# A change to a kernel

A Trainium2 kernel in raw Bass. Each change is traced through the code before it is run; then its result is given, and at the end why.

## The inputs

From the reference program:

~~~python
kernel_name = 'mk_xattn_ffn_d4_seqx_r4_09db22'
~~~

The reference program's inputs, by name, type and shape:

~~~text
x: float32 [4, 512, 256]
ctx_1024: float32 [4, 64, 256]
L0_xattn_Wq: float32 [256, 256]
L0_xattn_bq: float32 [256]
L0_xattn_Wkv: float32 [256, 512]
L0_xattn_bkv: float32 [512]
L0_xattn_Wo: float32 [256, 256]
L0_xattn_bo: float32 [256]
L0_ffn_router_w: float32 [256, 8]
L0_ffn_gate_proj: float32 [8, 256, 704]
L0_ffn_up_proj: float32 [8, 256, 704]
L0_ffn_down_proj: float32 [8, 704, 256]
L1_xattn_fm_w: float32 [16, 16]
L1_xattn_fm_b: float32 [16]
L1_xattn_fc_w: float32 [256, 512]
L1_xattn_fc_b: float32 [256]
L1_ffn_w_ln1: float32 [256]
L1_ffn_w_ln2: float32 [256]
L1_ffn_W_kvd: float32 [256, 64]
L1_ffn_W_qd: float32 [256, 64]
L1_ffn_W_ku: float32 [64, 128]
L1_ffn_W_qu: float32 [64, 128]
L1_ffn_W_vu: float32 [64, 256]
L1_ffn_W_ropeq: float32 [64, 128]
L1_ffn_W_ropek: float32 [256, 128]
L1_ffn_W_o: float32 [256, 256]
L1_ffn_Wg_s: float32 [256, 256]
L1_ffn_Wu_s: float32 [256, 256]
L1_ffn_Wd_s: float32 [256, 256]
L1_ffn_Wg_r: float32 [7, 256, 256]
L1_ffn_Wu_r: float32 [7, 256, 256]
L1_ffn_Wd_r: float32 [7, 256, 256]
L1_ffn_W_router: float32 [256, 7]
L1_ffn_routing_bias: float32 [7]
L2_ffn_w_gate: float32 [704, 256]
L2_ffn_w_up: float32 [704, 256]
L2_ffn_w_down: float32 [256, 704]
L3_xattn_w_q: float32 [256, 256]
L3_xattn_b_q: float32 [256]
L3_xattn_w_k: float32 [256, 256]
L3_xattn_b_k: float32 [256]
L3_xattn_w_v: float32 [256, 256]
L3_xattn_b_v: float32 [256]
L3_xattn_w_o: float32 [256, 256]
L3_xattn_b_o: float32 [256]
L3_ffn_Wg: float32 [256, 8]
L3_ffn_W1: float32 [8, 256, 512]
L3_ffn_W2: float32 [8, 256, 512]
L3_ffn_W3: float32 [8, 512, 256]
~~~

## The kernel

This version passes the check below. Parts that the changes do not touch are left out, as marked.

~~~python
from contextlib import ExitStack
import numpy as np
import concourse.bass as bass
from concourse import mybir
ALU = mybir.AluOpType
ACT = mybir.ActivationFunctionType
F32 = mybir.dt.float32
BF16 = mybir.dt.bfloat16
I32 = mybir.dt.int32
U32 = mybir.dt.uint32
AX_X = mybir.AxisListType.X
P = 128
B, S, D = 4, 512, 256
T = B * S // P
TB = S // P
KC = D // P
L = 64
H, HD = 16, 16
HC = H // KC
SCALE = HD ** -0.5
LAT = 64
HH = HD // 2
# ... lines 23 to 30 left out
def _constants():
    p = np.arange(P)
    parts = {
# ... lines 34 to 37 left out
        "head8": (p[:, None] // HD == np.arange(HC)[None, :]),
        "head4": (p[:, None] % (P // 2) // HD == np.arange(HC // 2)[None, :]),
        "parity": (p[:, None] // L == np.arange(2)[None, :]),
# ... lines 41 to 47 left out
        "iota64": np.tile(np.arange(L), (P, 1)),
# ... lines 49 to 55 left out
    for k, v in parts.items():
        CONST[k] = (at, at + v.shape[1])
        at += v.shape[1]
# ... lines 59 to 74 left out
def bcast(ap, axis, n):
    ap = ap.unsqueeze(axis)
    shape = list(ap.shape)
    shape[axis] = n
    return ap.broadcast_to(shape)
# ... lines 80 to 83 left out
def build(nc, ctx, ins, out):
    def sb(name, shape, dt=F32):
        return ctx.enter_context(nc.sbuf_tensor(name, shape, dt))
    consts = sb("consts", [P, ins["consts"].shape[1]])
# ... lines 88 to 94 left out
    ctx_tok = sb("ctx_tok", [L, B, D])
    ctxT = sb("ctxT", [P, KC, B, L])
    ctxT2 = sb("ctxT2", [P, KC, B, 2, L])
# ... lines 98 to 151 left out
    with ExitStack() as st:
# ... lines 153 to 156 left out
        tp = st.enter_context(nc.psum_tensor("ctx_tp", [P, KC, B * L], F32))
        ctx_load = st.enter_context(nc.sbuf_tensor("ctx_load", [P, B * L // P, D], F32))
        with nc.Block() as block:
            FIRST = 7
            @block.sync
            def _(sp):
# ... lines 163 to 170 left out
                for dst, src in loads[0:first_loads]:
                    sp.dma_start(dst, src).then_inc(weights_loaded[0], 16)
            @block.vector
            def _(dve):
                dve.wait_ge(loaded, 16 * FIRST)
                nc.vector.tensor_tensor(w.fm[:].rearrange("p (h d) -> p h d", d=HD), bcast(fm_rows[:], 1, HC),
                                        bcast(const("head8"), 2, HD), ALU.mult).then_inc(made, 1)
                nc.vector.tensor_copy(ident_h[:], ident).then_inc(prep, 1)
                nc.vector.tensor_copy(causal_h[:], const("causal")).then_inc(prep, 1)
                nc.vector.tensor_copy(before_h[:], const("before")).then_inc(prep, 1)
                nc.vector.tensor_copy(ones_h[:], ones).then_inc(prep, 1)
                dve.wait_ge(made, 1)
                for half, sign in ((slice(0, P // 2), 1.0), (slice(P // 2, P), -1.0)):
                    for u in range(2):
                        nc.vector.tensor_scalar(w.fm_signs[:, u, half], w.fm[:, u * P // 2:(u + 1) * P // 2], sign, None, ALU.mult)
                    nc.vector.tensor_scalar(w.fmb_signs[half, :], w.fmb[half, :], sign, None, ALU.mult).then_inc(prep, 1)
                dve.wait_ge(tr_done, 1)
                nc.vector.tensor_copy(ctxT[:].rearrange("p k b l -> p k (b l)"), tp[:]).then_inc(prep, 1)
                for k in range(KC):
                    nc.vector.tensor_copy(ctxT2[:, k], bcast(tp[:, k, :].rearrange("p (b l) -> p b l", b=B), 2, 2))\
                        .then_inc(prep, 1)
            @block.tensor
            def _(pe):
                pe.wait_ge(loaded, 16 * FIRST)
                for t in range(B * L // P):
# ... lines 196 to 198 left out
    def normalise(tag, x, xn, rms_weight=None, router=None, stats=None, stats_of_xn=None, arriving=None):
        with ExitStack() as st:
# ... lines 201 to 213 left out
            with nc.Block() as block:
# ... lines 215 to 219 left out
                def _(dve):
# ... lines 221 to 225 left out
                    nc.vector.tensor_tensor(dif[:], st6[:, :, 1], st6[:, :, 4], ALU.subtract).then_inc(step, 1)
# ... lines 227 to 245 left out
                    nc.vector.reciprocal(rstd[:], root[:]).then_inc(step, 1)
                    dve.wait_ge(step, 9 if rms_weight is None else 11)
                    for t in range(T):
                        if rms_weight is None:
                            nc.vector.tensor_scalar(xn[:, t, :], x[:, t, :], mean[:, t:t + 1], rstd[:, t:t + 1],
                                                    ALU.subtract, ALU.mult).then_inc(xn_ready, 1)
# ... lines 252 to 264 left out
                def _(act):
# ... lines 266 to 268 left out
                    for t in range(T if stats_of_xn is None else 0):
                        act.wait_ge(turned, t + 1)
                        nc.scalar.copy(xnT[:, :, t * P:(t + 1) * P], tp[t % 4][:]).then_inc(copied, 1)
# ... lines 272 to 298 left out
    def cross_attention(tag, wq, wk, wv, wo, bq, bk, bv, bo, features=False, loads=()):
        SG = 2 if features else 1
        VD = HD * SG
        OC = H * VD // P
        PAIRS = H // 2
        QC, HQ = KC * SG, HC // SG
        with ExitStack() as st:
            sem = Semaphores(nc, st, tag)
            tmp = lambda n, s: st.enter_context(nc.sbuf_tensor(f"{tag}_{n}", s, F32))
# ... lines 308 to 314 stand in the diff
            tmp_p = lambda n, s: prep.enter_context(nc.sbuf_tensor(f"{tag}_{n}", s, F32))
            kT, vt, vz = tmp_p("kT", [P, QC, B, L]), tmp_p("vt", [P, B, H, VD]), tmp_p("vz", [P, B, D])
            k_made, k_done, k_spread, v_made, v_done, v_exp, v_spread = (sem(n) for n in (
                "kmade", "kdone", "kspread", "vmade", "vdone", "vexp", "vspread"))
            with nc.Block() as block:
                @block.tensor
                def _(pe):
                    for g in range(QC):
                        if features:
                            last = nc.tensor.matmul(ob[g // 2][:, g % 2 * B * L:(g % 2 + 1) * B * L], w.fm_signs[:, g % 2, :],
# ... lines 325 to 327 left out
                                last = nc.tensor.matmul(qb[:, 2 * g:2 * g + 2, :], wk[:, k, g * P:(g + 1) * P],
                                                        ctxT[:, k].rearrange("p b l -> p (b l)"),
                                                        start=(k == 0), stop=(k == KC - 1))
                    last.then_inc(k_made, 1)
# ... lines 332 to 338 stand in the diff
                                last = nc.tensor.matmul(dst, lhs, wv[:, k, :], start=(k == 0), stop=(k == KC - 1))
                        last.then_inc(v_made, 1)
                @block.scalar
                def _(act):
                    if features:
                        act.wait_ge(k_made, 1)
                        for c in range(KC):
                            nc.scalar.activation(kT[:, 2 * c:2 * c + 2].rearrange("p g b l -> p (g b l)"), ob[c][:], ACT.Exp,
                                                 bias=w.fmb_signs[:, 0:1]).then_inc(k_done, 1)
                        for b in range(B):
                            act.wait_ge(v_done, b + 1)
                            for s in range(SG):
# ... lines 351 to 354 left out
                def _(pool):
                    nc.gpsimd.tensor_tensor(x[:], x[:], bcast(bo[:], 1, T), ALU.add)
                @block.vector
                def _(dve):
                    if not features:
                        dve.wait_ge(k_made, 1)
                        for c in range(KC):
                            nc.vector.tensor_scalar(kT[:, c].rearrange("p b l -> p (b l)"),
                                                    qb[:, 2 * c:2 * c + 2, :].rearrange("p a t -> p (a t)"),
# ... lines 364 to 370 stand in the diff
                                                    bcast(w.fmb_row[:], 1, H), ALU.add).then_inc(v_done, 1)
                        else:
                            nc.vector.tensor_tensor(vt[:, b].rearrange("p h d -> p (h d)"), src, bv[:],
                                                    ALU.add).then_inc(v_done, 1)
                    dve.wait_ge(k_done, KC)
                    for b in range(B):
                        for g in range(QC):
                            key = bcast(kT[:, g, b, :], 1, HQ)
                            mask = bcast(const("head4" if features else "head8"), 2, L)
                            nc.vector.tensor_tensor(kd[:, b, g], key, mask, ALU.mult).then_inc(k_spread, 1)
                    if features:
                        dve.wait_ge(k_spread, B * QC)
                        nc.vector.tensor_scalar(kd[:].rearrange("p b g h l -> p (b g h l)"),
                                                kd[:].rearrange("p b g h l -> p (b g h l)"), D ** -0.5, None,
                                                ALU.mult).then_inc(k_spread, 1)
                        dve.wait_ge(v_exp, SG * B)
                    else:
                        dve.wait_ge(v_done, B)
                    for b in range(B):
                        nc.vector.tensor_tensor(vd[:, b], vt[:, b].rearrange("p (r a) d -> p r a d", a=2),
                                                bcast(bcast(const("parity"), 1, PAIRS), 3, VD), ALU.mult)\
                            .then_inc(v_spread, 1)
            prep.close()
            qT = tmp("qT", [P, 2, QC, P])
            pr = [tmp(f"pr{j}", [P, H, L]) for j in range(2)]
            pT, ho, hoT = tmp("pT", [P, PAIRS, P]), tmp("ho", [P, H, VD]), tmp("hoT", [P, OC, P])
            mx, sm = tmp("mx", [P, H]), tmp("sm", [P, H])
            rs = [tmp(f"rs{j}", [P, H]) for j in range(2)]
            q_made, q_done, sc_made, max_done, less_done, exp_done, sum_done, rec_done, pt_made, pt_half, o_made, \
                o_done, ot_made, ot_done, y_made, added = (sem(n) for n in (
                    "q", "qd", "sc", "max", "less", "exp", "sum", "rec", "pt", "ptd", "o", "od", "ot", "otd", "y", "added"))
            PAIR = T // 2
            Q_OPS = 1 if features else KC
            with nc.Block() as block:
                if loads:
                    @block.sync
                    def _(sp):
                        for dst, src in loads:
                            sp.dma_start(dst, src).then_inc(weights_loaded[1], 16)
                        sp.wait_ge(weights_loaded[1], 16 * len(loads))
                @block.tensor
                def _(pe):
                    def queries(t):
                        for g in range(QC):
                            if features:
# ... lines 416 to 418 left out
                                for k in range(KC):
                                    last = nc.tensor.matmul(qb[:, g, :], wq[:, k, g * P:(g + 1) * P],
                                                            xnT[:, k, bass.ts(t, P)], start=(k == 0), stop=(k == KC - 1))
                        last.then_inc(q_made, 1)
# ... lines 423 to 430 stand in the diff
                        for c in range(OC):
                            last = nc.tensor.transpose(ob[j][:, c * P:(c + 1) * P],
                                                       ho[:].rearrange("p h d -> p (h d)")[:, c * P:(c + 1) * P], ident)
# ... lines 434 to 441 stand in the diff
                    def project(t):
                        pe.wait_ge(ot_done, t + 1)
                        if positive(t):
                            pe.wait_ge(added, t)
                        for c in range(OC):
                            last = nc.tensor.matmul(yb[:], hoT[:, c, :], wo[:, c, :], start=(c == 0), stop=(c == OC - 1))
                        last.then_inc(y_made, 1)
# ... lines 449 to 456 stand in the diff
                        t = i * 2
                        scores(t + 1, 1, i >> 1)
                        if not first:
                            turn_outputs(t - 1, 1)
                        turn_probs(t, 0)
                        if not last_pair:
                            queries(t + 2)
                        if not first:
                            project(t - 1)
                        values(t, 0, i >> 1)
                        if not last_pair:
                            scores(t + 2, 0, within((i + 1) >> 1, B))
                        turn_outputs(t, 0)
                        turn_probs(t + 1, 1)
                        if not last_pair:
                            queries(t + 3)
                        project(t)
                        values(t + 1, 1, i >> 1)
                    queries(0)
# ... lines 476 to 483 stand in the diff
                @block.scalar
                def _(act):
                    def queries(t, j):
                        act.wait_ge(q_made, t + 1)
                        if features:
                            nc.scalar.activation(qT[:, j], qb[:], ACT.Exp, bias=w.fmb_signs[:, 0:1]).then_inc(q_done, 1)
                        else:
                            for c in range(KC):
                                nc.scalar.activation(qT[:, j, c, :], qb[:, c, :], ACT.Identity, bias=bq[:, c:c + 1])\
                                    .then_inc(q_done, 1)
                    def exponentials(t, j):
                        act.wait_ge(less_done, t + 1)
                        nc.scalar.activation(pr[j][:], pr[j][:], ACT.Exp).then_inc(exp_done, 1)
                    def copy_outputs(t, j):
                        act.wait_ge(ot_made, t + 1)
                        nc.scalar.copy(hoT[:].rearrange("p c q -> p (c q)"), ob[j][:]).then_inc(ot_done, 1)
# ... lines 500 to 507 stand in the diff
                            copy_outputs(t - 1, 1)
                        copy_probs(t, 0)
                        if not last_pair:
                            queries(t + 2, 0)
                        exponentials(t + 1, 1)
                        copy_outputs(t, 0)
                        copy_probs(t + 1, 1)
                        if not last_pair:
                            queries(t + 3, 1)
                            exponentials(t + 2, 0)
# ... lines 518 to 521 left out
                    body(0, first=True)
                    with act.Fori(1, PAIR - 1) as i:
                        body(i)
                    body(PAIR - 1, last_pair=True)
                    copy_outputs(T - 1, 1)
# ... lines 527 to 542 stand in the diff
                        nc.vector.tensor_tensor(ho[:], ob[j][:].rearrange("p (h d) -> p h d", d=VD),
                                                bcast(rs[j][:], 2, VD), ALU.mult).then_inc(o_done, 1)
                    def add(t):
                        dve.wait_ge(y_made, t + 1)
                        nc.vector.tensor_tensor(x[:, t, :], yb[:], x[:, t, :], ALU.add).then_inc(added, 1)
# ... lines 548 to 550 left out
                    def body(i, first=False, last_pair=False):
                        t = i * 2
                        if not first:
                            divide(t - 1, 1)
                            statistics(t - 2)
                        sums(t, 0)
                        less_maximum(t + 1, 1)
                        if not first:
                            add(t - 1)
                        divide(t, 0)
                        if not first:
                            statistics(t - 1)
                        sums(t + 1, 1)
                        if not last_pair:
                            less_maximum(t + 2, 0)
                        add(t)
                    less_maximum(0, 0)
                    body(0, first=True)
                    with dve.Fori(1, PAIR - 1) as i:
                        body(i)
                    body(PAIR - 1, last_pair=True)
# ... lines 572 to 575 left out
    def latent_attention(tag, x):
# ... lines 577 to 579 left out
        with ExitStack() as st:
            sem = Semaphores(nc, st, tag)
            tmp = lambda n, s: st.enter_context(nc.sbuf_tensor(f"{tag}_{n}", s, F32))
            ps = lambda n, s: st.enter_context(nc.psum_tensor(f"{tag}_{n}", s, F32))
            stack = [st.enter_context(nc.sbuf_tensor(f"{tag}_stack_{n}", [P, 2 * HC, S], BF16)) for n in "kq"]
# ... lines 585 to 587 left out
            def load_stacks(sp, o):
                for n, order in enumerate((K_PARTS, Q_PARTS)):
                    for g, part in enumerate(order):
                        sp.dma_start(stack[n][g * HD:(g + 1) * HD, (o % 2) * HC:(o % 2 + 1) * HC, :],
                                     parts[n, part, o // KC, :, o % KC * HC:(o % KC + 1) * HC, :]).then_inc(stack_in, 16)
# ... lines 593 to 596 left out
            with nc.Block() as block:
                @block.vector
                def _(dve):
                    half = HH * H // 2
                    for dst, src in ((qr[:], w.ropeq[:]), *((kr[:, k, :], w.ropek[:, k, :]) for k in range(KC))):
                        nc.vector.tensor_scalar(dst[:, 0:half], src[:, half:], -1.0, None, ALU.mult)
                        nc.vector.tensor_copy(dst[:, half:], src[:, 0:half])
            with ExitStack() as s2:
                sem2 = Semaphores(nc, s2, f"{tag}p")
                ps2 = lambda n, s: s2.enter_context(nc.psum_tensor(f"{tag}p_{n}", s, F32))
                tmp2 = lambda n, s: s2.enter_context(nc.sbuf_tensor(f"{tag}p_{n}", s, F32))
# ... lines 608 to 615 left out
                pa, pr_ = [ps2(f"pa{n}", [P, S]) for n in range(2)], [ps2(f"pr{n}", [P, S]) for n in range(2)]
# ... lines 617 to 621 left out
                with nc.Block() as block:
                    @block.tensor
                    def _(pe):
# ... lines 625 to 656 left out
                        with pe.Fori(1, B) as b:
# ... lines 658 to 660 left out
                    def _(act):
                        with act.Fori(0, B) as b:
                            for n in range(2):
                                act.wait_ge(lat_made, b * 2 + n + 1)
                                nc.scalar.copy(lat[n][:], lp[n][0:LAT, :]).then_inc(lat_done, 1)
                            act.wait_ge(v_made, b + 1)
                            nc.scalar.copy(va[:, bass.ts(b, TB), :, :].rearrange("p t h d -> p t (h d)"), vp[:])\
                                .then_inc(v_done, 1)
                    @block.vector
                    def _(dve):
# ... lines 671 to 679 left out
                        def split_parts(b, kind):
# ... lines 681 to 691 left out
                            for n in range(2):
                                dve.wait_ge(split_step, o * 6 + 1 + n)
                                dve.wait_ge(split_done[n], o + 1)
                                nc.vector.scalar_tensor_tensor(rest[n], source[n][:], (1.0, SCALE)[n], part(n, 0),
                                                               ALU.mult, ALU.subtract).then_inc(split_step, 1)
# ... lines 697 to 699 left out
                            for n in range(2):
                                dve.wait_ge(split_step, o * 6 + 5 + n)
                                nc.vector.tensor_tensor(part(n, 2), rest[n], part(n, 1), ALU.subtract)\
# ... lines 703 to 705 left out
                        with dve.Fori(0, B) as b:
# ... lines 707 to 710 left out
                    def _(pool):
                        with pool.Fori(0, B) as b:
# ... lines 713 to 737 left out
            assert T * D == TB * HC * P
            with ExitStack() as s2:
                sem2 = Semaphores(nc, s2, f"{tag}a")
                ps2 = lambda n, s: s2.enter_context(nc.psum_tensor(f"{tag}a_{n}", s, F32))
                tmp2 = lambda n, s: s2.enter_context(nc.sbuf_tensor(f"{tag}a_{n}", s, F32))
                of_query = [slice(q * (q + 1) // 2 * P, (q + 1) * (q + 2) // 2 * P) for q in range(TB)]
                BLOCKS = TB * (TB + 1) // 2
# ... lines 745 to 747 left out
                pr, pT = tmp2("pr", [P, 2, BLOCKS * P]), tmp2("pT", [P, 2, BLOCKS, P])
                sc = [ps2(f"sc{q}", [P, S]) for q in range(TB)]
                GROUPS = [[0], [1], [2, 3]]
                tp = [ps2(f"tp{n}", [P, TB, P]) for n in range(len(GROUPS))]
                ob = ps2("ob", [P, S])
                sc_made, max_done, exp_done, rec_done, scaled, t_made, even_copied, odd_copied, cleared, v_laid, v_used, \
                    y_copied = (sem2(n) for n in (
                        "sc", "max", "exp", "rec", "scaled", "t", "tce", "tco", "clr", "vl", "vu", "y"))
                HEADS, CHUNKS = B * H, B * KC
                with nc.Block() as block:
                    @block.sync
                    def _(sp):
                        for o in range(1, CHUNKS):
                            if o >= 2:
                                sp.wait_ge(sc_made, (o - 1) * HC * TB)
# ... lines 763 to 765 left out
                    def _(dve):
                        def maxima(n):
                            for m, q in enumerate(reversed(range(TB))):
                                dve.wait_ge(sc_made, n * TB + m + 1)
                                nc.vector.tensor_reduce(nm[:, q:q + 1], sc[q][:, 0:(q + 1) * P], AX_X, ALU.max,
                                                        negate=True).then_inc(max_done, 1)
                        def invert(n):
                            for m, q in enumerate(reversed(range(TB))):
                                dve.wait_ge(exp_done, n * TB + m + 1)
                                nc.vector.reciprocal(rc[:, n & 1, q:q + 1], sums[:, n & 1, q:q + 1]).then_inc(rec_done, 1)
                        def copy(n):
                            dve.wait_ge(v_used, n + 1)
                            for g in (2, 1):
                                dve.wait_ge(t_made, n * 3 + 3 - g)
                                at = key_at[GROUPS[g][0]]
                                last = nc.vector.tensor_copy(pT[:, n & 1, at:at + 3, :], tp[g][:, 0:3, :])
                            last.then_inc(odd_copied, 1)
# ... lines 783 to 785 left out
                        with dve.Fori(0, HEADS - 1) as n:
                            maxima(n + 1)
                            invert(n + 1)
                            copy(n)
                        copy(HEADS - 1)
                    @block.scalar
                    def _(act):
                        def probabilities(n):
                            for m, q in enumerate(reversed(range(TB))):
                                act.wait_ge(max_done, n * TB + m + 1)
                                nc.scalar.activation(pr[:, n & 1, of_query[q]], sc[q][:, 0:(q + 1) * P], ACT.Exp,
                                                     bias=nm[:, q:q + 1], accum_out=sums[:, n & 1, q:q + 1]).then_inc(exp_done, 1)
                        def copy(n):
                            act.wait_ge(v_used, n + 1)
                            act.wait_ge(t_made, n * 3 + 3)
                            nc.scalar.copy(pT[:, n & 1, 0:TB, :], tp[0][:]).then_inc(even_copied, 1)
                        def step(n):
                            act.wait_ge(t_made, n * 3)
                            probabilities(n + 1)
                            copy(n)
                        def copy_outputs(o, at):
                            act.wait_ge(v_used, o * HC + HC + 2)
                            nc.scalar.copy(yT[:, at[0], at[1]], ob[:]).then_inc(y_copied, 1)
# ... lines 809 to 811 left out
                        copy(0)
                        with act.Fori(0, CHUNKS - 1) as o:
                            with act.Fori(0, HC) as h:
                                step(o * HC + h + 1)
                            copy_outputs(o, (o & 1, bass.ts(o >> 1, S)))
                        for n in range((CHUNKS - 1) * HC + 1, HEADS - 1):
                            step(n)
                        copy(HEADS - 1)
                        copy_outputs(CHUNKS - 1, (KC - 1, slice((B - 1) * S, B * S)))
                    @block.gpsimd
                    def _(pool):
                        def scale(n):
                            for m, q in enumerate(reversed(range(TB))):
                                pool.wait_ge(rec_done, n * TB + m + 1)
                                of = pr[:, n & 1, of_query[q]].unsqueeze(1)
                                nc.gpsimd.tensor_tensor(of, of, bcast(rc[:, n & 1, q:q + 1], 2, (q + 1) * P), ALU.mult)\
                                    .then_inc(scaled, 1)
                        def lay_values(o, h):
                            nc.gpsimd.tensor_copy(vz[:, :, bass.ds(h * (P + HD), HD)],
                                                  va[:, bass.ts(within(o >> 1, B), TB), within((o & 1) * HC + h, H), :])\
# ... lines 832 to 836 left out
                        for h in range(HC):
                            nc.gpsimd.tensor_copy(vz[:, :, h * (P + HD):h * (P + HD) + HD], va[:, 0:TB, h, :]).then_inc(v_laid, 1)
                        with pool.Fori(0, CHUNKS - 1) as o:
                            with pool.Fori(0, HC) as h:
                                n = o * HC + h
# ... lines 842 to 844 left out
                        for n in range((CHUNKS - 1) * HC + 2, HEADS):
                            scale(n)
                    @block.tensor
                    def _(pe):
                        def scores(n):
# ... lines 850 to 852 left out
                            for m, q in enumerate(reversed(range(TB))):
                                if positive(n):
                                    pe.wait_ge(exp_done, (n - 1) * TB + m + 1)
                                nc.tensor.matmul(sc[q][:, 0:(q + 1) * P], of_head(1)[:, q * P:(q + 1) * P],
                                                 of_head(0)[:, 0:(q + 1) * P], start=True, stop=False)
                                nc.tensor.matmul(sc[q][:, q * P:(q + 1) * P], ident_h[:], causal_h[:], start=False,
                                                 stop=True).then_inc(sc_made, 1)
                        def turn(n, odd):
                            for m, q in enumerate(reversed(range(TB))):
                                pe.wait_ge(scaled, n * TB + m + 1)
                                for k in reversed(range(q + 1)):
# ... lines 864 to 867 left out
                                    last = nc.tensor.transpose(tp[g][:, q - k + (TB - 2 if k == TB - 1 else 0), :],
                                                               pr[:, odd, at:at + P], ident)
# ... lines 870 to 990 left out
    def shared_expert(tag, w_gate, w_up, w_down, F, into):
        FC = F // P
        with ExitStack() as st:
            sem = Semaphores(nc, st, tag)
            tmp = lambda n, s: st.enter_context(nc.sbuf_tensor(f"{tag}_{n}", s, F32))
            ps = lambda n, s: st.enter_context(nc.psum_tensor(f"{tag}_{n}", s, F32))
# ... lines 997 to 1001 left out
            with nc.Block() as block:
                @block.sync
                def _(sp):
                    for dst, src in ((wg, w_gate), (wu, w_up), (wd, w_down)):
                        sp.dma_start(dst[:], src.rearrange("(k p) n -> p k n", p=P)).then_inc(loaded, 16)
# ... lines 1007 to 1068 left out
    def route(tag, lp, E, wt, slot, owner, token, bias, x, outer):
        NB = ROUTED
        with ExitStack() as st:
            sem = Semaphores(nc, st, f"{tag}r")
            tmp = lambda n, s, dt=F32: st.enter_context(nc.sbuf_tensor(f"{tag}r_{n}", s, dt))
            ps = lambda n, s: st.enter_context(nc.psum_tensor(f"{tag}r_{n}", s, F32))
# ... lines 1075 to 1092 left out
            lg_done, prob_done, max_done, idx_done, step, ranked, counted, weighed = (sem(n) for n in (
                "lgd", "prob", "max", "idx", "step", "rank", "count", "wt"))
            with nc.Block() as block:
# ... lines 1096 to 1134 left out
                def _(dve):
                    if E < NE:
                        nc.vector.memset(lg[:], NEG).then_inc(lg_done, 1)
                    if bias is not None:
                        nc.vector.tensor_tensor(lb[:, :, 0:E], lp[:, :, 0:E], bcast(bias[:], 1, T), ALU.add).then_inc(lg_done, 1)
# ... lines 1140 to 1143 left out
                    for t in range(T):
                        nc.vector.max(m8[:, t, :], lg[:, t, :]).then_inc(max_done, 1)
                    for t in range(T):
                        dve.wait_ge(max_done, t + 1)
# ... lines 1148 to 1156 left out
                    if bias is None:
                        nc.vector.tensor_tensor(diff[:], m8[:, :, 0], m8[:, :, 1], ALU.subtract).then_inc(weighed, 1)
                    else:
                        nc.vector.tensor_tensor(diff[:], m8[:, :, 0], m8[:, :, 1], ALU.add).then_inc(weighed, 1)
                        dve.wait_ge(weighed, 1)
                        nc.vector.reciprocal(tot[:], diff[:]).then_inc(weighed, 1)
# ... lines 1163 to 1168 left out
                    nc.vector.tensor_tensor(over[:], bcast(cnt[:], 2, T), bcast(const("full"), 1, NE), ALU.is_gt).then_inc(step, 1)
                    dve.wait_ge(step, 6)
                    nc.vector.tensor_reduce(nb[:], over[:], AX_X, ALU.add).then_inc(step, 1)
# ... lines 1172 to 1175 left out
                    nc.vector.tensor_reduce(first[:], part[:], AX_X, ALU.add).then_inc(step, 2)
# ... lines 1177 to 1183 left out
                    nc.vector.tensor_tensor(past[:, 0:NB, 0:E - 1], bcast(const("iotab")[:, 0:NB], 2, E - 1),
                                            bcast(first[:, 1:E], 1, NB), ALU.is_ge).then_inc(step, 1)
                    dve.wait_ge(step, 13)
                    for k in range(TOP):
                        nc.vector.tensor_reduce(sf[k][:], pick[k][:], AX_X, ALU.add).then_inc(step, 1)
                    dve.wait_ge(step, 14)
                    nc.vector.tensor_reduce(own[:, 0:NB], past[:, 0:NB, 0:E - 1], AX_X, ALU.add).then_inc(step, 1)
# ... lines 1191 to 1225 left out
    def blocks(tag, w_gate, w_up, w_down, F, NB, experts_n, owner, token):
# ... lines 1227 to 1232 left out
        with ExitStack() as st:
            sem = Semaphores(nc, st, f"{tag}b")
            tmp = lambda n, s: st.enter_context(nc.sbuf_tensor(f"{tag}b_{n}", s, F32))
            ps = lambda n, s: st.enter_context(nc.psum_tensor(f"{tag}b_{n}", s, F32))
# ... lines 1237 to 1254 left out
            with nc.Block() as block:
# ... lines 1256 to 1319 left out
                def _(pe):
# ... lines 1321 to 1349 left out
                    def body(i, last_block=False):
                        for j in (1, 0):
                            n = i * 2 + 2 - j
                            gate(n, j, i + 2 - j)
                            if not (last_block and j == 0):
                                turn_rows(n + 1, 1 - j, i + 2)
                            up_product(n, j)
                            down(n - 1, 1 - j, i + 1)
# ... lines 1358 to 1379 left out
                def _(dve):
# ... lines 1381 to 1398 left out
                    def body(i, last_block=False):
                        for j in (1, 0):
                            n = i * 2 + 2 - j
                            if not (last_block and j == 0):
                                copy_rows(n + 1, 1 - j)
                            hidden(n, j)
                            copy_out(n - 1, 1 - j, i)
# ... lines 1406 to 1410 left out
    def nearest_context(tag):
        with ExitStack() as st:
            sem = Semaphores(nc, st, tag)
            tmp = lambda n, s, dt=F32: st.enter_context(nc.sbuf_tensor(f"{tag}_{n}", s, dt))
            ps = lambda n, s: st.enter_context(nc.psum_tensor(f"{tag}_{n}", s, F32))
# ... lines 1416 to 1428 left out
            with nc.Block() as block:
                @block.scalar
                def _(act):
# ... lines 1432 to 1434 left out
                    for t in range(T):
# ... lines 1436 to 1439 left out
                        if t == TB:
                            act.wait_ge(c_turned, 1)
                            nc.scalar.copy(cnT[:], cp[:]).then_inc(c_copied, 1)
                    act.wait_ge(squared, T)
                    nc.scalar.activation(rt[:], ss[:], ACT.Sqrt).then_inc(rooted, 1)
                    for b in range(B):
                        act.wait_ge(hot_turned, b + 1)
                        nc.scalar.copy(ohT[b][:], tp[b % 2][:]).then_inc(hot_copied, 1)
                @block.vector
                def _(dve):
# ... lines 1450 to 1452 left out
                    nc.vector.tensor_reduce(ssc[:], sqc[:], AX_X, ALU.add).then_inc(summed, 1)
# ... lines 1454 to 1456 left out
                    nc.vector.reciprocal(ric[:], rtc[:]).then_inc(step, 1)
                    dve.wait_ge(step, B + 2)
                    nc.vector.tensor_tensor(cn[:], ctx_tok[:], bcast(ric[:], 2, D), ALU.mult).then_inc(step, 1)
# ... lines 1460 to 1462 left out
                    nc.vector.reciprocal(ri[:], rt[:]).then_inc(step, 1)
# ... lines 1464 to 1470 left out
                    for b in range(B):
# ... lines 1472 to 1476 left out
                        for t in range(b * TB, (b + 1) * TB):
                            nc.vector.max(m8[:, t, :], sim[:, t, :]).then_inc(max_done, 1)
                        for t in range(b * TB, (b + 1) * TB):
                            dve.wait_ge(max_done, t + 1)
# ... lines 1481 to 1524 left out
    def quantise(dve, jobs, done, base):
# ... lines 1526 to 1528 left out
        for dst, src, n, (am, sc, rc, a, mg), result, before in jobs:
# ... lines 1530 to 1533 left out
        for am, sc, rc, a, mg, src, dst, result, before in parts:
            nc.vector.tensor_reduce(am, src, AX_X, ALU.max, apply_absolute_value=True).then_inc(done, 1)
        for j, (am, sc, rc, a, mg, src, dst, result, before) in enumerate(parts):
            after(j, 1)
            nc.vector.tensor_scalar(rc, am, SIXTH_UP, 1e-12, ALU.mult, ALU.max).then_inc(done, 1)
        for am, sc, rc, a, mg, src, dst, result, before in parts:
            if before is not None and positive(before):
                dve.wait_ge(result, before)
            nc.vector.tensor_scalar(sc, am, SIXTH, 1e-12, ALU.mult, ALU.max).then_inc(done, 1)
        for j, (am, sc, rc, a, mg, src, dst, result, before) in enumerate(parts):
            after(j, 2)
            nc.vector.reciprocal(rc, rc).then_inc(done, 1)
        for j, (am, sc, rc, a, mg, src, dst, result, before) in enumerate(parts):
            after(j, 4)
            nc.vector.tensor_tensor(v3(a), src, bcast(rc, 2, FP4_BLOCK), ALU.mult).then_inc(done, 1)
        for j, (am, sc, rc, a, mg, src, dst, result, before) in enumerate(parts):
            after(j, 5)
            nc.vector.tensor_scalar(mg.bitcast(U32), a.bitcast(U32), EXPONENT, None, ALU.bitwise_and).then_inc(done, 1)
        for j, (am, sc, rc, a, mg, src, dst, result, before) in enumerate(parts):
            after(j, 6)
            nc.vector.tensor_scalar(mg, mg, 1.0, HALVES_OF_ONE, ALU.max, ALU.mult).then_inc(done, 1)
        for j, (am, sc, rc, a, mg, src, dst, result, before) in enumerate(parts):
            after(j, 7)
            nc.vector.tensor_tensor(a, a, mg, ALU.add).then_inc(done, 1)
        for j, (am, sc, rc, a, mg, src, dst, result, before) in enumerate(parts):
            after(j, 8)
            nc.vector.tensor_tensor(a, a, mg, ALU.subtract).then_inc(done, 1)
        for j, (am, sc, rc, a, mg, src, dst, result, before) in enumerate(parts):
            if before is None:
                after(j, 9)
                nc.vector.tensor_tensor(dst, v3(a), bcast(sc, 2, FP4_BLOCK), ALU.mult).then_inc(result, 1)
    def scale_rounded(pool, job, steps, count, free):
        dst, src, n, (am, sc, rc, a, mg), result, before = job
# ... lines 1567 to 1570 left out
        nc.gpsimd.tensor_tensor(v3(dst), v3(a[:, 0:n]), bcast(sc[:, 0:n // FP4_BLOCK], 2, FP4_BLOCK), ALU.mult).then_inc(result, 1)
    def quantise_buffers(tmp, n):
        return [tmp(f"q{n}_{k}", [P, n if k > 2 else n // FP4_BLOCK]) for k in range(5)]
    class Fp4Weights:
# ... lines 1575 to 1638 left out
        def copy(self, act):
            for n, (m, parts, dst) in enumerate(self.stage_jobs()):
                act.wait_ge(self.turned, n + 1)
                nc.scalar.copy(dst, self.tp[n % 2][0:dst.shape[0], 0:dst.shape[1]]).then_inc(self.copied, 1)
    def fp4_feed_forward(tag, F, weights):
# ... lines 1644 to 1646 left out
        with ExitStack() as st:
            sem = Semaphores(nc, st, tag)
            tmp = lambda n, s: st.enter_context(nc.sbuf_tensor(f"{tag}_{n}", s, F32))
            ps = lambda n, s: st.enter_context(nc.psum_tensor(f"{tag}_{n}", s, F32))
# ... lines 1651 to 1665 left out
            with nc.Block() as block:
# ... lines 1667 to 1710 left out
                def _(act):
                    def copy_rows(n):
# ... lines 1713 to 1715 left out
                        nc.scalar.copy(xT[:], xp[:]).then_inc(x_copied, 1)
# ... lines 1717 to 1856 left out
~~~

## The check

Each version is built for the chip and then run in the instruction-level simulator with its race detector on. The run must end, and the outputs must be finite and agree with the reference within bounds. A version can fail by a data race, a semaphore race, a deadlock, NaN or inf, wrong values, a read of memory that it has not written, or a refusal by the build. The simulator fills memory that was never written with NaN and refuses most reads of bytes that still belong to an earlier tile.

## Change 1, to the kernel above

~~~diff
--- before.py
+++ after.py
@@ -308,7 +308,18 @@
             ps = lambda n, s: st.enter_context(nc.psum_tensor(f"{tag}_{n}", s, F32))
             kd = tmp("kd", [P, B, QC, HQ, L])
             vd = tmp("vd", [P, B, PAIRS, 2, VD])
-            sc = [ps(f"sc{j}", [P, KC, HC * L]) for j in range(2)]
+            ROWS = 1 if features else 4
+            RP = P // ROWS
+            if features:
+                sc = [ps(f"sc{j}", [P, KC, HC * L]) for j in range(2)]
+                natural = list(range(PAIRS))
+                v_of = lambda b: sc[b // 2][:, b % 2, 0:D]
+            else:
+                banks = ps("sc", [P, ROWS, 2, KC * 2 * L])
+                sc = [banks[:, :, j, :] for j in range(2)]
+                natural = [s % KC * ROWS + s // KC for s in range(PAIRS)]
+                v_of = lambda b: banks[:, b, 0, :]
+            SB = sc[0].shape[1]
             ob = [ps(f"ob{j}", [P, H * VD]) for j in range(2)]
             qb, yb = ps("qb", [P, 4, P]), ps("yb", [P, D])
             prep = st.enter_context(ExitStack())
@@ -332,7 +343,7 @@
                     for b in range(B):
                         for k in range(KC):
                             lhs = ctxT2[:, k, b].rearrange("p a l -> p (a l)")
-                            dst = sc[b // 2][:, b % 2, 0:D]
+                            dst = v_of(b)
                             if features:
                                 last = nc.tensor.matmul(dst[:, k * P:(k + 1) * P], lhs, w.fm[:], start=True, stop=True)
                             else:
@@ -364,7 +375,7 @@
                                                     bk[:, c:c + 1], SCALE, ALU.add, ALU.mult).then_inc(k_done, 1)
                     for b in range(B):
                         dve.wait_ge(v_made, b + 1)
-                        src = sc[b // 2][:, b % 2, 0:D]
+                        src = v_of(b)
                         if features:
                             nc.vector.tensor_tensor(vz[:, b, :].rearrange("p (h d) -> p h d", d=HD),
                                                     src.rearrange("p (h d) -> p h d", d=HD),
@@ -423,8 +434,15 @@
                     def scores(t, j, b):
                         pe.wait_ge(q_done, (t + 1) * Q_OPS)
                         for g in range(QC):
-                            last = nc.tensor.matmul(sc[j][:, g // SG, g % SG * HQ * L:(g % SG + 1) * HQ * L], qT[:, j, g, :],
-                                                    kd[:, b, g].rearrange("p h l -> p (h l)"), start=True, stop=True)
+                            if features:
+                                last = nc.tensor.matmul(sc[j][:, g // SG, g % SG * HQ * L:(g % SG + 1) * HQ * L], qT[:, j, g, :],
+                                                        kd[:, b, g].rearrange("p h l -> p (h l)"), start=True, stop=True)
+                                continue
+                            for r in range(ROWS):
+                                of = slice(r * RP, (r + 1) * RP)
+                                last = nc.tensor.matmul(sc[j][:, r, g * 2 * L:(g + 1) * 2 * L], qT[of, j, g, :],
+                                                        kd[of, b, g, 2 * r:2 * r + 2].rearrange("p h l -> p (h l)"),
+                                                        start=True, stop=True)
                         last.then_inc(sc_made, 1)
                     def turn_outputs(t, j):
                         pe.wait_ge(o_done, t + 1)
@@ -434,8 +452,9 @@
                         last.then_inc(ot_made, 1)
                     def turn_probs(t, j):
                         pe.wait_ge(exp_done, t + 1)
+                        per = PAIRS // SB
                         for r in range(PAIRS):
-                            last = nc.tensor.transpose(sc[j][:, r // 4, (r % 4) * P:(r % 4 + 1) * P],
+                            last = nc.tensor.transpose(sc[j][:, r // per, (r % per) * P:(r % per + 1) * P],
                                                        pr[j][:, 2 * r:2 * r + 2, :].rearrange("p h l -> p (h l)"), ident)
                             if r % 4 == 3:
                                 last.then_inc(pt_made, 1)
@@ -449,8 +468,9 @@
                     def values(t, j, b):
                         for half in range(2):
                             pe.wait_ge(pt_half, t * 2 + half + 1)
-                            for r in range(half * 4, half * 4 + 4):
-                                last = nc.tensor.matmul(ob[j][:, r * 2 * VD:(r + 1) * 2 * VD], pT[:, r, :],
+                            for s in range(half * 4, half * 4 + 4):
+                                r = natural[s]
+                                last = nc.tensor.matmul(ob[j][:, r * 2 * VD:(r + 1) * 2 * VD], pT[:, s, :],
                                                         vd[:, b, r].rearrange("p a d -> p (a d)"), start=True, stop=True)
                         last.then_inc(o_made, 1)
                     def body(i, first=False, last_pair=False):
@@ -476,8 +496,12 @@
                     scores(0, 0, 0)
                     queries(1)
                     body(0, first=True)
-                    with pe.Fori(1, PAIR - 1) as i:
-                        body(i)
+                    if features:
+                        with pe.Fori(1, PAIR - 1) as i:
+                            body(i)
+                    else:
+                        for i in range(1, PAIR - 1):
+                            body(i)
                     body(PAIR - 1, last_pair=True)
                     turn_outputs(T - 1, 1)
                     project(T - 1)
@@ -500,8 +524,8 @@
                     def copy_probs(t, j):
                         for half in range(2):
                             act.wait_ge(pt_made, t * 2 + half + 1)
-                            nc.scalar.copy(pT[:, 4 * half:4 * half + 4, :].rearrange("p r q -> p (r q)"), sc[j][:, half, :])\
-                                .then_inc(pt_half, 1)
+                            nc.scalar.copy(pT[:, 4 * half:4 * half + 4, :].rearrange("p (c r) q -> p c (r q)", c=SB // 2),
+                                           sc[j][:, half * SB // 2:(half + 1) * SB // 2, :]).then_inc(pt_half, 1)
                     def body(i, first=False, last_pair=False):
                         t = i * 2
                         if not first:
@@ -527,16 +551,22 @@
                 @block.vector
                 def _(dve):
                     def less_maximum(t, j):
-                        s3 = sc[j][:].rearrange("p c (h l) -> p (c h) l", l=L)
+                        s4 = sc[j].rearrange("p c (h l) -> p c h l", l=L)
+                        m3 = mx[:].rearrange("p (c h) -> p c h", c=SB)
                         dve.wait_ge(sc_made, t + 1)
-                        nc.vector.tensor_reduce(mx[:], s3, AX_X, ALU.max).then_inc(max_done, 1)
+                        nc.vector.tensor_reduce(m3, s4, AX_X, ALU.max).then_inc(max_done, 1)
                         dve.wait_ge(max_done, t + 1)
-                        nc.vector.tensor_tensor(pr[j][:], s3, bcast(mx[:], 2, L), ALU.subtract).then_inc(less_done, 1)
+                        nc.vector.tensor_tensor(pr[j][:].rearrange("p (c h) l -> p c h l", c=SB), s4, bcast(m3, 3, L),
+                                                ALU.subtract).then_inc(less_done, 1)
                     def sums(t, j):
                         dve.wait_ge(exp_done, t + 1)
                         nc.vector.tensor_reduce(sm[:], pr[j][:], AX_X, ALU.add).then_inc(sum_done, 1)
                         dve.wait_ge(sum_done, t + 1)
-                        nc.vector.reciprocal(rs[j][:], sm[:]).then_inc(rec_done, 1)
+                        if features:
+                            nc.vector.reciprocal(rs[j][:], sm[:]).then_inc(rec_done, 1)
+                        else:
+                            nc.vector.reciprocal(rs[j][:].rearrange("p (g r a) -> p r g a", r=ROWS, a=2),
+                                                 sm[:].rearrange("p (r g a) -> p r g a", r=ROWS, a=2)).then_inc(rec_done, 1)
                     def divide(t, j):
                         dve.wait_ge(rec_done, t + 1)
                         dve.wait_ge(o_made, t + 1)
~~~

### Trace

1. The diff, hunk by hunk.
- Allocation: with `features=False`, `sc` becomes two views of one PSUM tensor `banks [P, 4, 2, 256]`. It adds `ROWS`, `RP`, `natural`, `v_of` and `SB`.
- Prep: `v_of(b)` replaces the PE destination and the DVE source for v.
- `scores`: four 32-row matmuls per `g`, each into `sc[j][:, r, ...]`.
- `turn_probs`: divides by `per` instead of 4.
- `values`: slot `s` of `pT` goes to pair `natural[s]`.
- PE loop: unrolled in Python when not features.
- `copy_probs`: copies `SB // 2` blocks per half.
- `less_maximum`: a 4-D view `s4` and a 3-D view `m3`.
- `sums`: a permuted reciprocal into `rs`.

2. PSUM layout. Before, `sc[j]` was `[P, 2, 512]` fp32, which is 4 KiB or two banks per j, so j=0 and j=1 held separate banks. Now one row of `banks` is 2 × 256 × 4 = 2048 bytes, one bank. `sc[0]` takes the low 1 KiB of all four banks and `sc[1]` the high 1 KiB of the same four. The total stays 8 KiB. With `ob` (two), `qb` and `yb` at most a bank each, eight banks suffice. Space closes.

3. Prep. For b = 0..3, `banks[:, b, 0, :]` is bank b, 256 columns, equal to D. PE writes bank b+1 while DVE reads bank b after `dve.wait_ge(v_made, b + 1)`. The banks are distinct, as before, and the block ends before the main one begins. Closed.

4. Does `scores` lose heads? Mask `head8` gives `p // 16 == a`, so rows 32r..32r+31 of `kd` are non-zero only for heads 2r and 2r+1. `kd[of, b, g, 2 * r:2 * r + 2]` takes exactly those. The output is 128 columns at `g * 128`, giving columns 0..127 and 128..255. Row starts 0, 32, 64 and 96 are legal tile positions. The Trainium skill's PSUM page says TensorE writes from different row tiles must not meet in one bank; row tile r always writes bank r, so that concern closes.

5. Head order. `pr` now holds index r*4 + g*2 + a, so pair s = 2r + g. `natural[s] = s % 2 * 4 + s // 2`: s=0 gives 0, s=1 gives 4, s=2 gives 1, s=7 gives 7. The true pair is 4g + r, which agrees. `values` reads `pT[:, s, :]` with `vd[:, b, r]` and writes natural columns of `ob`. `rs` viewed as (g r a) and permuted to r g a receives `sm` viewed as (r g a), so `rs` is in natural order for `divide`. Values agree.

6. Copies. `per` is 8 // 4 = 2, so transposes 0..3 fill banks 0 and 1 and transposes 4..7 fill banks 2 and 3. `copy_probs` half 0 reads blocks 0:2 and half 1 reads 2:4, each `[P, 2, 256]`, matching the destination. With features, SB = 2 and per = 4 give the old ranges. `s4` has three free dimensions, as the `vd` product already has, and only one input is PSUM, as VectorE requires. `m3` covers 4 × 4 or 2 × 8 entries of `mx`, all written by the reduce before the subtract. Closed.

7. WAR on the same bytes. `scores(t + 2, 0)` follows `values(t, 0, ...)`, whose waits `pt_half` cover both ACT copies of `sc[0]`. `turn_probs(t, 0)` waits for `exp_done`, which follows `less_done`, so DVE has finished reading. No byte-level race appears between equal j.

8. Now that j=0 and j=1 share banks, can two engines be in one bank together? Start of the main block:
- PE: `scores(0, 0, 0)`, ending in `sc_made` = 1; then `queries(1)`; then `body(0, first=True)` begins with `scores(1, 1, 0)`.
- `scores(1, 1, 0)` waits only for `pe.wait_ge(q_done, (t + 1) * Q_OPS)`, that is q_done ≥ 4, raised by the ACT `Identity` activations for tile 1.
- DVE: `less_maximum(0, 0)` waits for sc_made ≥ 1, then runs `tensor_reduce` over all 1024 elements of `sc[0]` and a subtract over them again.

Does anything make `scores(1, 1, 0)` wait for that DVE work? `q_done` comes from ACT `queries`, which waits for `q_made` alone. `max_done` and `less_done` are not awaited by PE there. Nothing orders them. DVE reads columns 0..255 of banks 0..3 on all 128 partitions while PE writes columns 256..511 of the same banks and partitions.

9. Do they overlap in time? By the VectorE page, a PSUM-sourced fp32 pass runs at one element per cycle, so 1024 elements take over 1 µs, and two passes over 2 µs. PE needs four small matmuls for `queries(1)` and ACT two short activations of 128 columns before `scores(1, 1, 0)` starts. That path is of the order of 1 µs, so PE writes well inside the DVE reads.

10. Middle trip, i = 3, t = 6. PE `turn_probs(6, 0)` waits for exp_done ≥ 7 and writes banks 0..3. DVE, in `sums(6, 0)` then `less_maximum(7, 1)`, reads the high halves of these banks, with only `sc_made` ≥ 8 awaited. ACT `copy_probs(6, 0)` then also reads banks 0..3 beside DVE. Neither pair has a wait. The last pair, i = 7, has the same shape with t = 14. The PSUM page states that collision goes by bank × quadrant, disjoint columns included, and that reads of two engines collide too.

11. Unrolling the PE loop: i is a Python number in 1..6, and `i >> 1` gives b = 0,1,1,2,2,3 as before. Semaphore totals stay one per tile (two for the halves), so the ACT and DVE loops still meet them. No deadlock appears.

12. Weighing. Index maps, shapes, counts and space all close. The sharing of each bank by both `sc` buffers leaves PE writes, DVE reads and ACT reads in one bank with no order, from the first pair onward and on any likely schedule. The remaining doubt is whether the simulator tests by bank or by byte. The forecast is a PSUM bank conflict, first at `scores(1, 1, 0)` against `less_maximum(0, 0)`.

Verdict before the run: it fails with a data race (chance of passing: 30 in 100).

### Result

The version failed with a data race.

~~~text
PsumBankConflict: PSUM bank conflict (core 0): PE WRITE(a0_sc) and the earlier DVE READ(a0_sc) both use PSUM bank 0, partitions 0-31, and nothing orders them: the earlier instruction is DVE instruction #75 and engine PE is only synchronized with DVE instructions through #73.
Prior Instruction I-1107 : DVE TensorTensor wait:S[a0_max]>=1 out=[dt.float32@a0_pr0_set:[[1024, 128], [1, 1024]]] in=[dt.float32@a0_sc_set:[[2048, 128], [512, 4], [1, 256]], dt.float32@a0_mx_set:[[16, 128], [1, 16], [0, 64]]] op=AluOpType.subtract  update:S[a0_less]++1
Current Instruction I-399 :  PE Matmult wait:S[a0_qd]>=4 out=[dt.float32@a0_sc_set+256:[[2048, 128], [1, 128]]] in=[dt.float32@a0_kd_set:[[4096, 32], [1, 128]], dt.float32@a0_qT_set+256:[[512, 32], [1, 128]]] start_tensor_calc=True stop_tensor_calc=True tile_size=(32, 128) tile_position=(0, 0) 
~~~

## Trying a fix

Step 8 found this: the matmul of `scores(1, 1, 0)`, at `a0_sc` offset 256 in bank 0, is unordered against `less_maximum(0, 0)`'s subtract, DVE #75; PE knows DVE only through #73. Repair: separate banks per `sc[j]`, with a PE wait between row tiles sharing one.

~~~diff
--- before.py
+++ after.py
@@ -311,13 +311,10 @@
             ROWS = 1 if features else 4
             RP = P // ROWS
+            sc = [ps(f"sc{j}", [P, KC, HC * L])[:] for j in range(2)]
+            v_of = lambda b: sc[b // 2][:, b % 2, 0:D]
             if features:
-                sc = [ps(f"sc{j}", [P, KC, HC * L]) for j in range(2)]
                 natural = list(range(PAIRS))
-                v_of = lambda b: sc[b // 2][:, b % 2, 0:D]
             else:
-                banks = ps("sc", [P, ROWS, 2, KC * 2 * L])
-                sc = [banks[:, :, j, :] for j in range(2)]
                 natural = [s % KC * ROWS + s // KC for s in range(PAIRS)]
-                v_of = lambda b: banks[:, b, 0, :]
             SB = sc[0].shape[1]
             ob = [ps(f"ob{j}", [P, H * VD]) for j in range(2)]
@@ -413,4 +410,5 @@
             PAIR = T // 2
             Q_OPS = 1 if features else KC
+            row_made = sem("row")
             with nc.Block() as block:
                 if loads:
@@ -434,14 +432,22 @@
                     def scores(t, j, b):
                         pe.wait_ge(q_done, (t + 1) * Q_OPS)
-                        for g in range(QC):
-                            if features:
+                        if features:
+                            for g in range(QC):
                                 last = nc.tensor.matmul(sc[j][:, g // SG, g % SG * HQ * L:(g % SG + 1) * HQ * L], qT[:, j, g, :],
                                                         kd[:, b, g].rearrange("p h l -> p (h l)"), start=True, stop=True)
-                                continue
-                            for r in range(ROWS):
-                                of = slice(r * RP, (r + 1) * RP)
-                                last = nc.tensor.matmul(sc[j][:, r, g * 2 * L:(g + 1) * 2 * L], qT[of, j, g, :],
-                                                        kd[of, b, g, 2 * r:2 * r + 2].rearrange("p h l -> p (h l)"),
-                                                        start=True, stop=True)
+                        else:
+                            per = ROWS // SB
+                            for a in range(per):
+                                if a > 0:
+                                    last.then_inc(row_made, 1)
+                                    pe.wait_ge(row_made, t + 1)
+                                for g in range(QC):
+                                    for c in range(SB):
+                                        r = c * per + a
+                                        of = slice(r * RP, (r + 1) * RP)
+                                        at = (a * QC + g) * 2 * L
+                                        last = nc.tensor.matmul(sc[j][:, c, at:at + 2 * L], qT[of, j, g, :],
+                                                                kd[of, b, g, 2 * r:2 * r + 2].rearrange("p h l -> p (h l)"),
+                                                                start=True, stop=True)
                         last.then_inc(sc_made, 1)
                     def turn_outputs(t, j):
~~~

Each `sc[j]` regains two whole banks, so PE, DVE and ACT working on opposite j no longer meet. Row tiles 0 and 2 run first, then 1 and 3 after `row_made` reaches t + 1, one increment per tile. Flat score order stays r*256 + g*128, so `natural` and the reciprocal permutation still agree. The PSUM total is unchanged. The remaining risks are one more semaphore and a wrong-value fault the conflict hid; both look small. Chance of passing: 87 in 100.

The patched version passed the check.

The patch cures the fault: each `sc[j]` again has two banks. Two row tiles now share each bank, so tiles 1 and 3 wait on `row_made` for tiles 0 and 2, and at most two row tiles can be in flight together where change 1 allowed four. The shared tensor `banks` goes; the 32-row matmuls, the head order and the unrolled PE loop stay. No run tested that wait or the regrouping alone, so the pass does not show the wait needed; the patched version was not run on a chip.

## Why change 1 failed

The deciding rule is in the message and on the Trainium skill's PSUM page: two engines must be kept apart by bank and 32-partition quadrant, disjoint columns included.

The original kernel and the patched version leave these accesses unordered too, but there each `sc{j}` is its own 4 KiB tensor, so its two banks protect it.

A chip would be harmed when the accesses overlap: the page measured `PSUM_COLLISION` and wrong reads for this pairing. This kernel on a chip: not run.

The trace in hindsight. Step 8 decided it, naming the very pair of the message.

Step 11's "Semaphore totals stay one per tile (two for the halves)" is false if read of every semaphore: `q_done` also rises by 2 per tile, as `Q_OPS` = `KC` = 2. The deadlock conclusion stands.

Step 10, read literally, has `sums(6, 0)` read the banks too. `sums` reads only `pr` and `sm` in SBUF; the DVE reads of the banks there are those of `less_maximum(7, 1)`, and the pairs that step 10 names remain.

Step 9's timing rests partly on unprinted prologue lines; the message needs only missing order.

The result settles step 12's doubt: the check goes by bank and partitions, since the columns are disjoint. No run stopped at step 10's further pairs; the patched version gives each `sc[j]` its own banks, so those pairs share no bank there. Step 4's concern, closed by one bank per row tile, comes back there because two row tiles share a bank; `row_made` answers it.

To carry over. When a change re-lays PSUM buffers, compute which 2 KiB bank each one occupies, and check that every pair of accesses by two engines that now shares a bank and quadrant is ordered, directly or through a chain, even on disjoint columns and even when both are reads.
